# A change to a kernel

A Trainium2 kernel in raw Bass. Each change is traced through the code before it is run; then its result is given, and at the end why.

## The inputs

From the reference program:

~~~python
kernel_name = 'mk_gnn_preln_d2_gnn_r8_03b80a'
~~~

The reference program's inputs, by name, type and shape:

~~~text
x: float32 [6250, 256]
src: int32 [200000]
dst: int32 [200000]
edge_attr_16: float32 [200000, 16]
edge_type_8: int32 [200000]
L0_gnn_W1: float32 [256, 256]
L0_gnn_b1: float32 [256]
L0_gnn_W2: float32 [256, 256]
L0_gnn_b2: float32 [256]
L0_gnn_eps: float32 [1]
L1_gnn_weight: float32 [8, 256, 256]
L1_gnn_h_bias: float32 [256]
L1_gnn_loop_weight: float32 [256, 256]
~~~

## The kernel

This version passes the check below. Parts that the changes do not touch are left out, as marked.

~~~python
import concourse.bass as bass
from concourse import mybir
from contextlib import ExitStack
F32 = mybir.dt.float32
F16 = mybir.dt.float16
I32 = mybir.dt.int32
ALU = mybir.AluOpType
ACT = mybir.ActivationFunctionType
AX = mybir.AxisListType
def expected_node(e, N, E):
    return N * (e / E) ** 2
def hot_layout(N, E, regions, wd, wb):
# ... lines 13 to 69 left out
    for _ in range(40):
# ... lines 71 to 78 left out
def gnn_program(nc, x, src, dst, edge_type, W1, b1, W2, b2, eps, Wrel, rel_bias, Wloop, out):
    N, D = x.shape
    E, = src.shape
    R = Wrel.shape[0]
    P = 128
    C = D // P
    KT = 8
    GE = KT * P
    NG = -(-E // GE)
    TAIL = E - (NG - 1) * GE
    WHOLE, OVER = divmod(TAIL, P)
    NB = 2
    GB = NG // NB
    HG = GB
    HT = HG * KT
    NR = NG - HG
    SLOTS = 3
    W = 80
    NW = -(-N // W)
    NT = -(-N // P)
    LAST = (NT - 1) * P
# ... lines 100 to 109 left out
    WB = 10
    WD = 128
    WS = 16
# ... lines 113 to 115 left out
    NN = 4
    DRIFT = 40
    RING = 512
    SLACK = P
    EDGE = WS
    PRE = 2
    WIDE = GB // 16 * 16
    SQ = N // W * W + 2 * W
    QUARTER = NG // 4 * KT
    assert NG == NB * GB and WIDE < GB - 1 and WIDE % 32 == 0 and 0 < OVER < P and OVER % 32 == 0 and NCH == 4 and C == 2
    assert (NT - 1) % ST == 0 and KEYS <= 512 and W <= SLACK and NOWHERE > N + W
    REGIONS = ((0, 184, 8), (184, 250, 6), (250, 362, 4), (362, 392, 3), (392, 470, 3), (470, 666, 2), (666, 784, 1))
    bins, supers = hot_layout(N, E, REGIONS, WD, WB)
    NBIN, NSUP = len(bins), len(supers)
    DENSE = C * NA
    bin_of = [n for n, (a, z) in enumerate(bins) for _ in range(a, z)]
    super_of = [i for i, (a, z) in enumerate(supers) for _ in range(a, z)]
# ... lines 133 to 139 stand in the diff
    tiles_by, dense_by, dense_at = hot_tables(bins, supers, DENSE, NSLOT, NSLOT - 40, 2,
                                              (0.72, 0.93, 0.215, 0.22, 0.4, 0.7), 2)
    B1, W1N = 4, 16
    HG1 = 22
    HT1 = HG1 * KT
    KEYS1 = R * NA * B1
# ... lines 146 to 151 stand in the diff
    starts1 = [bins1[a][0] for a, _ in supers1]
    HOT1 = 60
    tiles1_by, dense1_by, dense1_at = hot_tables(bins1, supers1, DENSE, KT * (HOT1 + 2), KT * HOT1 - 4, 2,
# ... lines 155 to 162 left out
    for i in range(NSUP - 2):
        for piece in range(4):
            zero_at.setdefault(dense_at[i] + 1 + piece, []).append((i, piece))
    def hot_ready(j):
        for i in range(NSUP):
# ... lines 168 to 184 stand in the diff
        plan[r] = j
    order = [plan[r] for r in sorted(plan)]
    number = {j: n for n, j in enumerate(order)}
# ... lines 188 to 201 left out
    def noded_by(s):
        if s < LATE:
            return 0 if s < 0 else min(HT // NN, counted(s - 1) // NN + 2)
        return min((HT + HT1) // NN, counted(s - 1) // NN + 2)
    def evacuated_by(s):
        t = counted(s - 1)
        return bin_of[t] if t < HT + HT1 else NBIN + NBIN1
# ... lines 209 to 220 stand in the diff
        return sum(1 for j in tiles if j <= top - RING // P)
    BIN_REGIONS = ((HT1, 296, 8), (296, 392, 4), (392, 592, 4), (592, 784, 2), (784, 1128, 2),
# ... lines 223 to 246 stand in the diff
    QUIET = HOT1 + 3
# ... lines 248 to 271 stand in the diff
    msg_rows = nc.dram_tensor("msg_rows", (NT * P, R * D), F32, kind="Internal").ap()
    msg_table = msg_rows.rearrange("n (r d) -> (n r) d", r=R)
    rest_rows = nc.dram_tensor("rest_rows", (NT * P, D), F32, kind="Internal").ap()
    h1_rows = nc.dram_tensor("h1_rows", (NT * P, D), F32, kind="Internal").ap()
    msg_list = nc.dram_tensor("msg_list", (P, NG * KT), I32, kind="Internal").ap()
    dst_list = nc.dram_tensor("dst_list", (P, NG * KT), F32, kind="Internal").ap()
    with ExitStack() as ctx:
        def sb(name, shape, dt=F32):
            return ctx.enter_context(nc.sbuf_tensor(name, shape, dt))
        def sem(name):
            return ctx.enter_context(nc.semaphore(name))
        HCOLS, CCOLS = NT * D, NA * WD
        big = sb("big", [P, HCOLS + 2 * CCOLS])
        rows = sb("rows", [P, SLOTS, KT, D])
# ... lines 286 to 291 left out
        src_idx = sb("src_idx", [P, NG, KT], I32)
        local = sb("local", [P, NR, KT])
        typed = sb("typed", [P, NG, KT])
        keys = sb("keys", [P, HT])
        lows = sb("lows", [P, HT])
        base_i = sb("base_i", [1, NG], I32)
        ring_i = sb("ring_i", [1, NG], I32)
        bins_i = sb("bins_i", [1, NTB], I32)
# ... lines 300 to 314 stand in the diff
        w1 = sb("w1", [P, C, D])
# ... lines 316 to 332 left out
        hot = store[:, 0:C * HOTW].rearrange("p (c n) -> p c n", c=C)
        ring = store[:, C * HOTW:C * (HOTW + RING + SLACK)].rearrange("p (c n) -> p c n", c=C)
# ... lines 335 to 359 left out
        TCOLS = C * R * (RING + EDGE)
        typed_flat = late(0, TCOLS).rearrange("p (r n) -> p r n", r=C * R)
# ... lines 362 to 364 left out
        SCOLS = C * R * P
        front_flat = late(HCOLS + CCOLS, SCOLS).rearrange("p (r n) -> p r n", r=C * R)
# ... lines 367 to 371 left out
        out_sb = [w2[:, n] for n in range(2)]
# ... lines 373 to 401 left out
        bank = [psum[:, n] for n in range(8)]
        GATHER, COUNT, DENSED, FRONT, BACK, MSG = (0, 5), (1, 2), 3, 4, 5, (6, 7)
# ... lines 404 to 419 left out
        s_typeC = sem("s_typeC")
# ... lines 421 to 431 left out
        s_binmask = sem("s_binmask")
# ... lines 433 to 441 left out
        s_h0 = sem("s_h0")
        s_hpad = sem("s_hpad")
        s_h0st = sem("s_h0st")
        s_rows = [sem(f"s_rows{n}") for n in range(SLOTS)]
        s_onehot = sem("s_onehot")
        s_group = sem("s_group")
        s_added = sem("s_added")
        s_zero = sem("s_zero")
        s_merge = sem("s_merge")
# ... lines 451 to 456 left out
        s_super = sem("s_super")
# ... lines 458 to 480 left out
        s_apart = sem("s_apart")
        s_typehot = sem("s_typehot")
        s_key1 = sem("s_key1")
        s_bin = sem("s_bin")
        s_binned = sem("s_binned")
        s_joined = sem("s_joined")
# ... lines 487 to 494 left out
        s_rin = [sem(f"s_rin{n}") for n in range(2)]
        s_fin = sem("s_fin")
        s_out = sem("s_out")
        s_outst = [sem(f"s_outst{n}") for n in range(2)]
        s_chk = sem("s_chk")
        s_chkT = sem("s_chkT")
        s_flag = sem("s_flag")
        q_pass = [sem(f"q_pass{n}") for n in range(2)]
# ... lines 503 to 536 left out
        def _(sp):
# ... lines 538 to 589 left out
            def load_final(n):
                if n >= 2:
                    sp.wait_ge(s_out, n - 1)
                sp.dma_start(rest_in[n % 2], tile_of(rest_rows, final_order[n])).then_inc(s_rin[n % 2], 16)
            for n, (view, tiles) in enumerate(homes):
                sp.wait_ge(s_made, HT + 2 * n)
# ... lines 596 to 600 left out
            for n, f in enumerate(final_order):
                sp.wait_ge(s_out, n + 1)
                if f < NT - 1:
                    sp.dma_start(tile_of(out, f), out_sb[n % 2]).then_inc(s_outst[n % 2], 16)
                else:
                    for a, z in ((0, SPLIT), (SPLIT, LEFT)):
                        sp.dma_start(out[LAST + a:LAST + z, :], out_sb[n % 2][a:z]).then_inc(s_outst[n % 2], 16)
                if n + 2 < NT:
                    load_final(n + 2)
            sp.wait_ge(s_outst[0], 16 * (NT // 2 + 2))
            sp.wait_ge(s_outst[1], 16 * (NT // 2))
            sp.wait_ge(s_flag, 1)
            fits = sp.value_load(in_windows[0:1, 0:1], min_val=0, max_val=1)
            with sp.If(fits == 0):
                sp.wait_ge(q_zero, 1)
                for to, of in ((slow_dst, dst_list), (slow_msg, msg_list)):
                    sp.dma_start(to.rearrange("p g k -> p (g k)"), of).then_inc(q_lists, 16)
                for to, of in ((slow_wloop, Wloop.rearrange("(k p) d -> p k d", p=P)),
# ... lines 619 to 623 left out
                    sp.dma_start(to, of).then_inc(q_lists, 16)
# ... lines 625 to 639 left out
                def final(j):
                    sp.wait_ge(q_out, j + 1)
                    sp.dma_start(rest, tile_of(rest_rows, j)).then_inc(q_rin, 16)
                    sp.wait_ge(q_out, j + 2)
# ... lines 644 to 651 left out
        def _(pool):
# ... lines 653 to 663 left out
            nc.gpsimd.memset(ring, 0.0).then_inc(s_clear, 1)
            pool.wait_ge(s_listT, 12)
            nc.gpsimd.memset(cnt[:, 0], 0.0).then_inc(s_clear, 1)
            def gather(seq, g, table, of):
                b = seq % SLOTS
                former = seq - SLOTS
# ... lines 670 to 676 stand in the diff
                        in_offset=bass.IndirectOffsetOnAxis(ap=of[:, k:k + 1], axis=0),
# ... lines 678 to 693 stand in the diff
                def gather_slow(layer, table, of):
                    with pool.Fori(0, NG) as g:
                        pool.wait_ge(q_done, g + (layer * NG + 1))
                        nc.gpsimd.tensor_copy(slow_idx[:], of[:, bass.ds(g, 1), :].rearrange("p g k -> p (g k)")
# ... lines 698 to 713 left out
        def _(act):
# ... lines 715 to 777 left out
            def hide(n):
# ... lines 779 to 783 left out
                for o in range(C):
                    last = nc.scalar.activation(hidden[:, o], bank[FRONT][:, D + o * P:D + (o + 1) * P], ACT.Relu,
                                                bias=b1_c[:, o:o + 1])
# ... lines 787 to 791 left out
            def norm(n, stored=True):
                act.wait_ge(s_shift1, n + 1)
                if stored and n >= 1:
# ... lines 795 to 811 stand in the diff
                now = number[plan[r]] if r in plan else None
                was = number[plan[r - 1]] if r - 1 in plan else None
                for q in range(KT):
                    if q == 0 and was is not None:
# ... lines 816 to 822 stand in the diff
                    if q == 4 and now is not None:
                        hide(now)
                        if not is_hot(order[now]):
# ... lines 826 to 855 left out
            def free_ring(f):
                pos = f * P % RING
                if pos == 0 and f:
                    nc.scalar.copy(typed_flat[:, :, RING:RING + EDGE], zero1[:].unsqueeze(2).broadcast_to(
                        [P, C * R, EDGE])).then_inc(s_unedged, 1)
                nc.scalar.copy(typed_flat[:, :, pos:pos + P], zero1[:].unsqueeze(2).broadcast_to([P, C * R, P])
                               ).then_inc(s_free, 1)
            for r in range(ROUNDS1):
                for q in range(KT):
# ... lines 865 to 867 left out
                    for i in range(NSUP1 - 1):
                        if dense1_at[i] == KT * r + q:
                            for piece in range(4):
# ... lines 871 to 878 stand in the diff
                    if q == 1 and r - 1 in finals and finals[r - 1]:
                        act.wait_ge(s_fin, final_no[finals[r - 1]] + 1)
                        free_ring(finals[r - 1])
# ... lines 882 to 905 left out
        def _(dve):
# ... lines 907 to 911 left out
            nc.vector.memset(check[:], 0.0)
            nc.vector.memset(bound[:], 0.0)
            nc.vector.memset(first, 0.0)
            nc.vector.memset(h[96:P, NT - 1], 0.0).then_inc(s_hpad, 1)
# ... lines 916 to 923 stand in the diff
            nc.vector.tensor_copy(part_f[:], part_i).then_inc(s_iota, 1)
            dve.wait_ge(s_iota, 2)
            nc.vector.tensor_scalar(ident[:], iota_p[:], part_f[:], None, ALU.is_equal).then_inc(s_ident, 1)
            def stage_in(n, tiles):
# ... lines 928 to 1027 left out
            def offsets1(i):
# ... lines 1029 to 1032 left out
                dve.wait_ge(s_offs, NSUP + i + 1)
                nc.vector.tensor_scalar(offs1_i[:, a:z], offs1_f[:, a:z], 0.0, float(W1N - B1), ALU.max, ALU.min
                                        ).then_inc(s_offsets, 1)
            def hot_spans(row, op):
                nc.vector.tensor_reduce(check[0:1, row, 10:11], offs1_f, axis=AX.X, op=op)
                nc.vector.tensor_reduce(check[0:1, row, 11:12], starts1_f, axis=AX.X, op=op)
                nc.vector.tensor_reduce(check[0:1, row, 3:4], offs_f, axis=AX.X, op=op)
                nc.vector.tensor_reduce(check[:, row, 4:5], ahead, axis=AX.X, op=op).then_inc(s_spans, 1)
# ... lines 1041 to 1046 stand in the diff
                nc.vector.tensor_tensor(drift, drift, supers_i[:], ALU.add)
                dve.wait_ge(s_chk, 2)
                nc.vector.scalar_tensor_tensor(out=steps, in0=steps, scalar=-node_at(KT), in1=base_i[:],
                                               op0=ALU.mult, op1=ALU.add).then_inc(s_chk, 1)
# ... lines 1051 to 1057 left out
            def deferred(s):
# ... lines 1059 to 1071 left out
                if 7 <= s <= 13:
                    for i in range(3 * s - 20, min(3 * s - 17, NSUP)):
                        offsets(i)
                if 14 <= s <= 17:
# ... lines 1076 to 1082 stand in the diff
                    hot_spans(s - 19, ops[s - 19])
                if s in (21, 22):
# ... lines 1085 to 1087 left out
                if s == DEFER:
                    dve.wait_ge(s_spans, 6)
                    dve.wait_ge(s_regs, 1)
                    dve.wait_ge(s_binmask, 1)
                    dve.wait_ge(s_offsets, NSUP + NSUP1)
# ... lines 1093 to 1168 left out
            def add_front(i, joined):
# ... lines 1170 to 1176 left out
                cols = front_flat[:, :, bass.ds(at, W1N)]
                nc.vector.tensor_tensor(cols, cols, bank[DENSED1][:, 0:C * R * W1N].rearrange(
                    "p (r w) -> p r w", w=W1N), ALU.add).then_inc(s_super, 1)
            def add_super(i, merged):
                at = dve.value_load(supers_i[0:1, i:i + 1], min_val=0, max_val=HOTW - WD)
# ... lines 1182 to 1188 left out
                cols = hot[:, :, bass.ds(at, WD)]
                nc.vector.tensor_tensor(cols, cols, bank[DENSED][:, 0:C * WD].rearrange("p (c w) -> p c w", c=C),
                                        ALU.add).then_inc(s_super, 1)
            def merge(m, j, done):
                pos = j * P % RING
                dve.wait_ge(s_added, done)
                cols = hot[:, :, j * P:(j + 1) * P]
                if pos == 0:
                    nc.vector.tensor_tensor(cols, cols, ring[:, :, RING:RING + SLACK], ALU.add).then_inc(s_part, 1)
                    dve.wait_ge(s_part, sum(1 for a, k in merges.items() if k <= j and k * P % RING == 0))
                nc.vector.tensor_tensor(cols, cols, ring[:, :, pos:pos + P], ALU.add).then_inc(s_merge, 1)
            def group_one_hots(g):
                if g >= 2:
# ... lines 1202 to 1210 stand in the diff
                else:
# ... lines 1212 to 1218 stand in the diff
            def aggregate(n, j, done, parts):
                if n == 0:
# ... lines 1221 to 1226 left out
                    dve.wait_ge(s_y1, n)
                if is_hot(j):
# ... lines 1229 to 1234 stand in the diff
                    of = ring[:, :, j * P % RING:j * P % RING + P]
                if is_hot(j) or j * P % RING:
                    nc.vector.scalar_tensor_tensor(out=agg[:], in0=front, scalar=eps1[:], in1=of,
                                                   op0=ALU.mult, op1=ALU.add).then_inc(s_agg, 1)
                    return
                nc.vector.scalar_tensor_tensor(out=agg[:], in0=front, scalar=eps1[:], in1=of,
                                               op0=ALU.mult, op1=ALU.add).then_inc(s_part, 1)
                dve.wait_ge(s_part, parts)
                nc.vector.tensor_tensor(agg[:], agg[:], ring[:, :, RING:RING + SLACK], ALU.add).then_inc(s_agg, 1)
# ... lines 1244 to 1265 left out
            def biased(n):
                dve.wait_ge(s_h1, n + 1)
                nc.vector.tensor_tensor(x1[:], x1[:], bias_r[:], ALU.add).then_inc(s_x1b, 1)
            parts = sum(1 for j in merges.values() if j * P % RING == 0)
            for r in range(ROUNDS):
                now = number[plan[r]] if r in plan else None
                was = number[plan[r - 1]] if r - 1 in plan else None
                g = r - PRE
# ... lines 1274 to 1280 stand in the diff
                        merge(r, merges[r], g)
                    if q == 1 and now is not None:
# ... lines 1283 to 1296 left out
                    while n < evacuated_by(s) or t < made_by(s):
# ... lines 1298 to 1300 left out
                        if t < made_by(s):
                            make(t)
# ... lines 1303 to 1309 stand in the diff
                    dve.wait_ge(s_binned, n)
# ... lines 1311 to 1317 stand in the diff
                dve.wait_ge(s_binned, done)
                dve.wait_ge(s_clear, 3)
                dve.wait_ge(s_super, NSUP + supers_in)
                nc.vector.tensor_tensor(front_flat, front_flat, typed_flat[:, :, 0:P], ALU.add).then_inc(s_joined, 1)
            def join_edge(f, done):
                dve.wait_ge(s_binned, done)
                cols = typed_flat[:, :, 0:EDGE]
                nc.vector.tensor_tensor(cols, cols, typed_flat[:, :, RING:RING + EDGE], ALU.add).then_inc(s_edge, 1)
            def finish(n):
                dve.wait_ge(s_fin, n + 1)
                dve.wait_ge(s_rin[n % 2], 16 * (n // 2 + 1))
                if n >= 2:
                    dve.wait_ge(s_outst[n % 2], 16 * (n // 2))
# ... lines 1331 to 1337 stand in the diff
                        add_bin(n)
                    if q == 0 and r - 1 in finals:
# ... lines 1340 to 1350 stand in the diff
                            evacuate(n)
# ... lines 1352 to 1357 left out
            with dve.If(fits == 0):
                def clear_sums():
                    nc.vector.memset(sums, 0.0).then_inc(q_added, 1)
                def slow_sums(layer):
                    with dve.Fori(0, NG) as g:
                        nc.vector.tensor_scalar(window, iota_p[:, 0:W], -float(W), None, ALU.add).then_inc(q_window, 1)
                        with dve.Fori(0, NW) as w:
# ... lines 1365 to 1374 left out
                            cols = sums[:, :, bass.ds(w * W, W)]
# ... lines 1376 to 1420 left out
                def final(j):
                    nc.vector.tensor_copy(agg[:], sums[:, :, bass.ds(j * P, P)] if later(j, 1) else sums[:, :, 0:P]
                                          ).then_inc(q_agg, 1)
                    dve.wait_ge(q_fin, j + 1)
                    dve.wait_ge(q_rin, 16 * j + 16)
                    if later(j, 1):
                        dve.wait_ge(q_outst, 16 * j)
                    nc.vector.scalar_tensor_tensor(out=slow_out, in0=bank[FRONT][:, 0:D], scalar=HALF,
                                                   in1=rest, op0=ALU.mult, op1=ALU.add).then_inc(q_out, 1)
# ... lines 1430 to 1433 left out
        def _(pe):
# ... lines 1435 to 1479 left out
            def densify(d):
# ... lines 1481 to 1491 left out
                mm = nc.tensor.matmul(bank[DENSED][:, c * WD:(c + 1) * WD], h[:, a, c * P:(c + 1) * P],
# ... lines 1493 to 1495 left out
            def densify_typed(d):
                i, k = divmod(d, DENSE)
                c, a = divmod(k, NA)
                if k == 0:
                    pe.wait_ge(s_evac, NBIN + 4 * supers1[i][1])
                    if i >= 1:
                        pe.wait_ge(s_super, NSUP + i)
                    else:
                        pe.wait_ge(s_resident, 16 * len(homes))
                        pe.wait_ge(s_added, NR)
                mm = nc.tensor.matmul(bank[DENSED1][:, c * R * W1N:(c + 1) * R * W1N], h1_at[a][:, c * P:(c + 1) * P],
                                      cnt1[:, a].rearrange("p r w -> p (r w)"), start=a == 0, stop=a == NA - 1)
                if k == DENSE - 1:
# ... lines 1509 to 1525 stand in the diff
                        mm.then_inc(s_group, 1)
            def turn_h0(n, of):
# ... lines 1528 to 1548 left out
            for r in range(ROUNDS):
                now = number[plan[r]] if r in plan else None
                g = r - PRE
                for q in range(KT):
# ... lines 1553 to 1556 left out
                        first_layer(now)
# ... lines 1558 to 1565 stand in the diff
                        densify(d)
                    if s == DEFER + KT:
# ... lines 1568 to 1588 stand in the diff
                        mm.then_inc(s_bin, 1)
            def turn_h1(n, f, of, quiet):
# ... lines 1591 to 1596 left out
                if quiet:
                    pe.wait_ge(s_super, NSUP + NSUP1)
# ... lines 1599 to 1602 left out
            def final(n, f, done):
                pos = f * P % RING
                pe.wait_ge(s_turned, n + 1)
                if n >= 1:
                    pe.wait_ge(s_out, n)
                else:
                    pe.wait_ge(s_late, 48)
                for c in range(C):
                    nc.tensor.matmul(bank[FRONT][:, 0:D], h1t[:, c], wloop[:, c], start=c == 0, stop=False)
# ... lines 1612 to 1617 stand in the diff
                        pe.wait_ge(s_edge, f * P // RING)
                for c in range(C):
                    for r in range(R):
                        of = typed_sums[:, c, r, pos:pos + P] if f else front_sums[:, c, r]
                        last = nc.tensor.matmul(bank[FRONT][:, 0:D], of, wrel[:, c, r],
# ... lines 1623 to 1641 stand in the diff
                def slow_sums(layer):
# ... lines 1643 to 1695 left out
def kernel(**inputs):
# ... lines 1697 to 1702 left out
    for name in _INS:
        a = _np.ascontiguousarray(inputs[name])
        arrays[f"in_{name}_dram"] = a
        args.append(nc.dram_tensor(f"in_{name}_dram", a.shape, _mybir.dt.from_np(a.dtype), kind="ExternalInput").ap())
# ... lines 1707 to 1710 left out
~~~

## The check

Each version is built for the chip and then run in the instruction-level simulator with its race detector on. The run must end, and the outputs must be finite and agree with the reference within bounds. A version can fail by a data race, a semaphore race, a deadlock, NaN or inf, wrong values, a read of memory that it has not written, or a refusal by the build. The simulator fills memory that was never written with NaN and refuses most reads of bytes that still belong to an earlier tile. The race detector takes semaphore waits and drains, with what follows from them, as order. Queue order serves between TensorE's matmuls and transposes, except in the row-tile case below; on another engine it does not order a compute instruction's write after an earlier compute instruction's read, whatever the distance. It also counts as data races, when nothing orders them, two engines on one PSUM bank and 32-partition quadrant, reads included; two matmuls from different row tiles of one tiling mode into one bank and quadrant; and two Pool instructions in which different Q7 cores both read or both write the same 16 partitions, the cores being counted from each operand's start partition. A wait on an engine's compute instruction covers its earlier compute instructions. Most reads of SBUF or PSUM bytes last written under another tensor's name are refused, padding included.

## Change 1, to the kernel above

~~~diff
--- before.py
+++ after.py
@@ -133,7 +133,10 @@
     bin_start = [a for a, _ in bins]
     def node_at(tile):
         return expected_node(tile * P, N, E)
-    HOTW = max(int(node_at(bin_start[supers[-1][0]])) + DRIFT + WD + 2,
+    ASIDE, ASIDE1 = 2, 4
+    JOINT = int(node_at(HT)) // P
+    order0 = list(range(HG + ASIDE, NG)) + list(range(HG, HG + ASIDE))
+    HOTW = max(int(node_at((HG + ASIDE - 1) * KT)) + DRIFT + W, int(node_at(bin_start[supers[-1][0]])) + DRIFT + WD + 2,
                (int(node_at(HT) + DRIFT + WB) // P + 1) * P)
     assert HOTW >= node_at(HT) + DRIFT
     NSLOT = KT * (PRE + NR)
@@ -146,6 +149,7 @@
     KB = KEYS1 // 4
     NE1 = 3
     NR1 = NG - HG1
+    order1 = list(range(HG1 + ASIDE1, NG)) + list(range(HG1, HG1 + ASIDE1))
     REGIONS1 = ((0, 56, 8), (56, 112, 4), (112, HT1, 2))
     bins1, supers1 = hot_layout(N, E, REGIONS1, W1N, B1)
     NBIN1, NSUP1 = len(bins1), len(supers1)
@@ -168,17 +172,19 @@
             after = node_at(bin_start[supers[i + 1][0]]) if i + 1 < NSUP else node_at(HT)
             if i + 1 == NSUP or after - DRIFT >= P * (j + 1):
                 return -(-(dense_at[i] + 1) // KT)
+    def ring_ready(j):
+        for r in range(1, NR - ASIDE):
+            if node_at((HG + ASIDE + r) * KT) - DRIFT >= P * (j + 1):
+                return PRE + r
+        return PRE + NR - ASIDE
     def tail_ready(j):
-        for r in range(1, NR):
-            if node_at((HG + r) * KT) - DRIFT >= P * (j + 1):
-                return PRE + r
-        return PRE + NR
+        return PRE + NR if j == JOINT else ring_ready(j)
     def is_hot(j):
-        return P * j < node_at(HT) + DRIFT + WB
+        return j <= JOINT
     def is_tail(j):
-        return P * (j + 1) > node_at(HT) - DRIFT
+        return j >= JOINT
     plan = {}
-    for ready, j in sorted((hot_ready(j) if is_hot(j) else tail_ready(j), j) for j in range(NT)):
+    for ready, j in sorted((tail_ready(j) if is_tail(j) else hot_ready(j), j) for j in range(NT)):
         r = ready
         while r in plan:
             r += 1
@@ -209,12 +215,12 @@
     def supers_by(s):
         return dense_done(s - 1) // DENSE
     assert evacuated_by(clear_at[-1] + 2) < supers[0][1] and counted(LATE - 1) == HT
-    merges = {tail_ready(j): j for j in range(NT) if is_hot(j) and is_tail(j)}
+    merges = {ring_ready(JOINT): JOINT}
+    assert [j for j in range(NT) if is_hot(j) and is_tail(j)] == [JOINT]
     freed = [(r, j) for r in range(ROUNDS) for j in ((merges[r],) if r in merges else ()) + (
         (plan[r],) if r in plan and not is_hot(plan[r]) else ())]
     ring_tiles = [j for _, j in freed]
     assert ring_tiles == sorted(ring_tiles) and HOTW >= P * (max(merges.values()) + 1)
-    assert len(merges) == sum(1 for j in range(NT) if is_hot(j) and is_tail(j))
     assert all(max(r, tail_ready(j)) == r for r, j in plan.items() if is_tail(j))
     def ring_needs(g, tiles):
         top = int(node_at(g * KT) + DRIFT + W - 1) // P
@@ -223,24 +229,27 @@
                    (1128, 1176, 1), (1176, NG * KT, 1))
     type_bins = [(t, t + m) for a, z, m in BIN_REGIONS for t in range(a, z, m)]
     NTB = len(type_bins)
-    type_bins = [(a, z) for a, z in type_bins if a <= (NG - 1) * KT + WHOLE]
-    first_bin = [sum(1 for a, _ in type_bins if a < g * KT) for g in range(NG + 1)]
-    CALM = HG1 + HOT1 + 2
+    bin_at = {a: n for n, (a, _) in enumerate(type_bins)}
+    bins_of = [[b for b in type_bins if b[0] // KT == g and b[0] <= (NG - 1) * KT + WHOLE] for g in order1]
+    type_bins = [b for some in bins_of for b in some]
+    first_bin = [sum(len(some) for some in bins_of[:r]) for r in range(NR1 + 1)]
     bin_bank, bin_former = [], []
-    for n, (a, _) in enumerate(type_bins):
-        bin_bank.append(n % 2 if a < CALM * KT else n % 4)
+    for n in range(len(type_bins)):
+        bin_bank.append(n % 2 if n < first_bin[HOT1 + 2] else n % 4)
         bin_former.append(max((i for i in range(n) if bin_bank[i] == bin_bank[n]), default=None))
     def bin_needs(n):
+        if n >= first_bin[NR1 - ASIDE1]:
+            return 0
         top = int(node_at(type_bins[n][0]) + DRIFT + WS - 1) // P
         return max(0, top - RING // P + 1)
     def final_ready(j):
-        for r in range(1, NR1):
-            if node_at((HG1 + r) * KT) - DRIFT >= P * (j + 1):
+        for r in range(1, NR1 - ASIDE1):
+            if node_at((HG1 + ASIDE1 + r) * KT) - DRIFT >= P * (j + 1):
                 return r
-        return NR1
+        return NR1 - ASIDE1
     JOIN = final_ready(0)
     finals = {}
-    for r, j in sorted((max(final_ready(j), 0 if j else HOT1 + 2), j) for j in range(NT)):
+    for r, j in sorted((final_ready(j) if j else NR1, j) for j in range(NT)):
         while r in finals:
             r += 1
         finals[r] = j
@@ -248,24 +257,24 @@
     final_order = [finals[r] for r in sorted(finals)]
     final_no = {j: n for n, j in enumerate(final_order)}
     ROUNDS1 = max(finals) + 2
-    assert final_order[0] == 1 and sorted(final_order[k] for k in range(NT) if final_order[k]) == [
+    assert final_order[0] == 1 and final_order[-1] == 0 and finals[NR1] == 0 and sorted(final_order[k] for k in range(NT) if final_order[k]) == [
         j for j in final_order if j]
-    def typed_part(g, q):
-        tiles = tiles_of(g)
-        every = []
-        for n in range(first_bin[g], first_bin[g + 1]):
-            a, z = type_bins[n][0] - g * KT, min(type_bins[n][1] - g * KT, tiles)
-            every += [(n, c, k, k == a, k == z - 1) for c in range(C) for k in range(a, z)]
+    def typed_part(r, q):
+        g, every = order1[r], []
+        for n in range(first_bin[r], first_bin[r + 1]):
+            a, z = type_bins[n][0] - g * KT, min(type_bins[n][1] - g * KT, tiles_of(g))
+            some = [(n, c, k, k == a, k == z - 1) for c in range(C) for k in range(a, z)]
+            every += sorted(some, key=lambda mm: (mm[2], mm[1])) if r == NR1 - 1 else some
         return every[len(every) * q // KT:len(every) * (q + 1) // KT]
     def bins_after(r, q):
         r, q = (r, q - 1) if q else (r - 1, KT - 1)
         if not 0 <= r < NR1:
             return []
-        return [n for n, c, _, _, last_one in typed_part(HG1 + r, q) if c == C - 1 and last_one]
+        return [n for n, c, _, _, last_one in typed_part(r, q) if c == C - 1 and last_one]
     def tiles_of(g):
         return WHOLE + 1 if g == NG - 1 else KT
     def group_of(seq):
-        return HG + seq if seq < NR else HG1 + seq - NR
+        return order0[seq] if seq < NR else order1[seq - NR]
     def rows_count(seq):
         return 16 * sum(tiles_of(group_of(n)) for n in range(seq % SLOTS, seq + 1, SLOTS))
     h0_rows = nc.dram_tensor("h0_rows", (NT * P, D), F32, kind="Internal").ap()
@@ -300,15 +309,16 @@
         offs_i = sb("offs_i", [1, NBIN], I32)
         supers_i = sb("supers_i", [1, NSUP], I32)
         offs1_i = sb("offs1_i", [1, NBIN1], I32)
+        aside_i = sb("aside_i", [1, ASIDE], I32)
         supers1_i = sb("supers1_i", [1, NSUP1], I32)
         iota_h = sb("iota_h", [P, KEYS1], F16)
         iota_p = sb("iota_p", [P, P])
         part_f = sb("part_f", [P, 1])
         ident = sb("ident", [P, P])
         zero1 = sb("zero1", [P, 1])
-        check = sb("check", [P, 2, 12])
-        bound = sb("bound", [P, 2, 12])
-        broken = sb("broken", [P, 2, 12])
+        check = sb("check", [P, 2, 16])
+        bound = sb("bound", [P, 2, 16])
+        broken = sb("broken", [P, 2, 16])
         worst = sb("worst", [P, 2])
         slow_idx = sb("slow_idx", [P, KT], I32)
         in_windows = sb("in_windows", [1, 1], I32)
@@ -670,7 +680,7 @@
                 if 0 <= former < NR:
                     pool.wait_ge(s_group, former + 1)
                 elif former >= NR:
-                    pool.wait_ge(s_bin, first_bin[group_of(former) + 1])
+                    pool.wait_ge(s_bin, first_bin[former - NR + 1])
                 for k in range(tiles_of(g)):
                     pool.indirect_dma_start(
                         out=rows[:, b, k], out_offset=None, in_=table,
@@ -678,16 +688,16 @@
                     ).then_inc(s_rows[b], 16)
             pool.wait_ge(s_srcC, 4)
             pool.wait_ge(s_h0st, 16 * (SETS + 1))
-            for g in range(NR):
-                gather(g, HG + g, h0_rows, src_idx[:, HG + g])
+            for n, g in enumerate(order0):
+                gather(n, g, h0_rows, src_idx[:, g])
             pool.wait_ge(s_super, NSUP)
             nc.gpsimd.memset(cnt1, 0.0)
             nc.gpsimd.memset(front_flat, 0.0).then_inc(s_clear, 1)
             pool.wait_ge(s_hT, last_low)
             nc.gpsimd.memset(typed_flat, 0.0).then_inc(s_typed0, 1)
             pool.wait_ge(s_h1st, 16 * NT)
-            for g in range(HG1, NG):
-                gather(NR + g - HG1, g, h1_rows, src_idx[:, g])
+            for n, g in enumerate(order1):
+                gather(NR + n, g, h1_rows, src_idx[:, g])
             pool.wait_ge(s_flag, 1)
             fits = pool.value_load(in_windows[0:1, 0:1], min_val=0, max_val=1)
             with pool.If(fits == 0):
@@ -795,17 +805,17 @@
                     act.wait_ge(s_h1st, 16 * n)
                 nc.scalar.activation(h1[:], x1[:], ACT.Relu, bias=shift[:, 0, 0:1], scale=rstd[:, 0, 0:1]
                                      ).then_inc(s_h1, 1)
-            def typed_one_hots(g):
-                seq = NR + g - HG1
-                if seq - 2 >= NR:
-                    act.wait_ge(s_bin, first_bin[g - 1])
+            def typed_one_hots(r):
+                seq = NR + r
+                if r >= 2:
+                    act.wait_ge(s_bin, first_bin[r - 1])
                 else:
                     act.wait_ge(s_group, seq - 1)
                 for k in range(KT):
                     last = nc.scalar.activation(onehot[:, seq % 2, k], iota_p[:], ACT.Square,
-                                                bias=typed[:, g, k:k + 1], scale=-1.0)
+                                                bias=typed[:, order1[r], k:k + 1], scale=-1.0)
                 last.then_inc(s_apart, 1)
-                act.wait_ge(s_apart, g - HG1 + 1)
+                act.wait_ge(s_apart, r + 1)
                 nc.scalar.activation(onehot[:, seq % 2], onehot[:, seq % 2], ACT.Relu, bias=one1[:], scale=-1.0
                                      ).then_inc(s_typehot, 1)
             for r in range(ROUNDS):
@@ -816,7 +826,7 @@
                         norm(was)
                     if q == 2 and r == PRE + NR - 1:
                         act.wait_ge(s_typeC, 4)
-                        typed_one_hots(HG1)
+                        typed_one_hots(0)
                     if q == 2 and r in merges:
                         act.wait_ge(s_merge, sum(1 for a in merges if a <= r))
                         zero_ring(merges[r])
@@ -871,8 +881,8 @@
                                 clear_count(i, piece)
                     if q == (0 if r >= QUIET else 5) and r in finals:
                         turned(final_no[finals[r]], bank[BACK if r >= QUIET else FRONT])
-                    if q == 0 and HG1 + r + 1 < NG:
-                        typed_one_hots(HG1 + r + 1)
+                    if q == 0 and r + 1 < NR1:
+                        typed_one_hots(r + 1)
                     if q == 1 and r == JOIN:
                         act.wait_ge(s_joined, 1)
                         free_ring(0)
@@ -916,8 +926,11 @@
             dve.wait_ge(s_hpad, 1)
             nc.vector.memset(first[0:1], 1.0).then_inc(s_iota, 1)
             for n, most in ((0, W - 1), (1, W - 1), (2, W - 1), (3, WD - WB), (4, WB - 1), (5, DRIFT),
-                            (6, WS - 1), (7, WS - 1), (8, WS - 1), (9, B1 - 1), (10, W1N - B1), (11, P - W1N)):
+                            (6, WS - 1), (7, WS - 1), (8, WS - 1), (9, B1 - 1), (10, W1N - B1), (11, P - W1N), (12, P * (JOINT + 1) - 1), (13, P - 1),
+                            (14, P - WS)):
                 nc.vector.memset(bound[:, 0, n:n + 1], float(most))
+            nc.vector.memset(bound[0:1, 1, 15:16], float(P * JOINT))
+            nc.vector.memset(bound[0:1, 0, 15:16], float(N))
             dve.wait_ge(s_const, 1)
             nc.vector.tensor_copy(iota_h[:, 0:KEYS], iota_i[:, 0:KEYS])
             nc.vector.tensor_copy(iota_p[:], iota_i[:, 0:P])
@@ -1041,6 +1054,10 @@
             def drifts():
                 for i, (a, _) in enumerate(supers):
                     nc.vector.memset(drift[:, i:i + 1], -node_at(bin_start[a]))
+                for n, g in ((12, HG + ASIDE), (13, HG1 + ASIDE1), (14, HG1 + ASIDE1 - 1), (15, HG)):
+                    for row in range(2 if n == 15 else 1):
+                        nc.vector.tensor_copy(check[0:1, row, n:n + 1], base_i[:, g:g + 1])
+                nc.vector.tensor_scalar(aside_i[:], base_i[:, HG:HG + ASIDE], 0.0, float(HOTW - W), ALU.max, ALU.min)
                 nc.vector.tensor_copy(steps, iota_i[0:1, 0:NG]).then_inc(s_chk, 1)
                 dve.wait_ge(s_chk, 1)
                 nc.vector.tensor_tensor(steps, steps, steps, ALU.mult).then_inc(s_chk, 1)
@@ -1076,7 +1093,10 @@
                     for i in range(3 * s - 42, min(3 * s - 39, NSUP1)):
                         offsets1(i)
                 if s == 18:
-                    nc.vector.tensor_scalar(bins_i[:], bins_i[:], RING - 1, None, ALU.bitwise_and).then_inc(s_binmask, 1)
+                    aside = bin_at[(HG1 + ASIDE1) * KT]
+                    nc.vector.tensor_scalar(bins_i[:, aside:], bins_i[:, aside:], RING - 1, None, ALU.bitwise_and)
+                    nc.vector.tensor_scalar(bins_i[:, 0:aside], bins_i[:, 0:aside], 0.0, float(P - WS), ALU.max, ALU.min
+                                            ).then_inc(s_binmask, 1)
                 if s in (19, 20):
                     if s == 19:
                         dve.wait_ge(s_offs, NSUP + NSUP1)
@@ -1202,9 +1222,15 @@
                     dve.wait_ge(s_group, g - 1)
                 nc.vector.tensor_tensor(
                     onehot[:, g % 2, :, 0:W], steps_p.unsqueeze(1).broadcast_to([P, KT, W]),
-                    local[:, g].unsqueeze(2).broadcast_to([P, KT, W]), ALU.is_equal).then_inc(s_onehot, 1)
+                    local[:, order0[g] - HG].unsqueeze(2).broadcast_to([P, KT, W]), ALU.is_equal).then_inc(s_onehot, 1)
             def add_group(seq, zeroed):
-                at = dve.value_load(ring_i[0:1, HG + seq:HG + seq + 1], min_val=0, max_val=RING - 1)
+                aside = seq - (NR - ASIDE)
+                if aside < 0:
+                    at = dve.value_load(ring_i[0:1, order0[seq]:order0[seq] + 1], min_val=0, max_val=RING - 1)
+                else:
+                    at = dve.value_load(aside_i[0:1, aside:aside + 1], min_val=0, max_val=HOTW - W)
+                    dve.wait_ge(s_super, NSUP)
+                    dve.wait_ge(s_merge, len(merges))
                 dve.wait_ge(s_group, seq + 1)
                 if seq == 0:
                     dve.wait_ge(s_clear, 1)
@@ -1212,7 +1238,7 @@
                     dve.wait_ge(s_added, seq)
                 if zeroed:
                     dve.wait_ge(s_zero, zeroed)
-                cols = ring[:, :, bass.ds(at, W)]
+                cols = (ring if aside < 0 else hot)[:, :, bass.ds(at, W)]
                 nc.vector.tensor_tensor(cols, cols, bank[GATHER[seq % 2]][:, 0:C * W].rearrange("p (c w) -> p c w", c=C),
                                         ALU.add).then_inc(s_added, 1)
             front = bank[FRONT][:, 0:D].rearrange("p (c n) -> p c n", c=C)
@@ -1229,6 +1255,7 @@
                     dve.wait_ge(s_super, done)
                     if is_tail(j):
                         dve.wait_ge(s_merge, len(merges))
+                        dve.wait_ge(s_added, NR)
                     of = hot[:, :, j * P:(j + 1) * P]
                 else:
                     dve.wait_ge(s_added, done)
@@ -1274,7 +1301,7 @@
                 for q in range(KT):
                     s = KT * r + q
                     if q == 0 and 1 <= g <= NR:
-                        add_group(g - 1, ring_needs(HG + g - 1, ring_tiles))
+                        add_group(g - 1, ring_needs(order0[g - 1], ring_tiles))
                     for i in range(supers_by(s - 1), supers_by(s)):
                         add_super(i, sum(1 for a in merges if a < r or a == r and q > 1))
                     if q == 1 and r in merges:
@@ -1303,7 +1330,15 @@
                             t += 1
                     deferred(s)
             def add_bin(n):
-                at = dve.value_load(bins_i[0:1, n:n + 1], min_val=0, max_val=RING - 1)
+                index = bin_at[type_bins[n][0]]
+                if n < first_bin[NR1 - ASIDE1]:
+                    at = dve.value_load(bins_i[0:1, index:index + 1], min_val=0, max_val=RING - 1)
+                    of = typed_flat
+                else:
+                    at = dve.value_load(bins_i[0:1, index:index + 1], min_val=0, max_val=P - WS)
+                    dve.wait_ge(s_super, NSUP + NSUP1)
+                    dve.wait_ge(s_joined, 1)
+                    of = front_flat
                 if n == 0:
                     dve.wait_ge(s_typed0, 1)
                 else:
@@ -1311,7 +1346,7 @@
                 if bin_needs(n):
                     dve.wait_ge(s_free, bin_needs(n))
                 dve.wait_ge(s_bin, n + 1)
-                cols = typed_flat[:, :, bass.ds(at, WS)]
+                cols = of[:, :, bass.ds(at, WS)]
                 nc.vector.tensor_tensor(cols, cols, bank[bin_bank[n]][:, 0:C * P].rearrange(
                     "p (r w) -> p r w", r=C * R), ALU.add).then_inc(s_binned, 1)
             def join_front(done, supers_in):
@@ -1331,7 +1366,6 @@
                 nc.vector.scalar_tensor_tensor(out=out_sb[n % 2], in0=bank[FRONT][:, 0:D], scalar=HALF,
                                                in1=rest_in[n % 2], op0=ALU.mult, op1=ALU.add).then_inc(s_out, 1)
             for r in range(ROUNDS1):
-                g = HG1 + r
                 for q in range(KT):
                     s = LATE + KT * r + q
                     for n in bins_after(r, q):
@@ -1340,11 +1374,11 @@
                         finish(final_no[finals[r - 1]])
                     if q == 0:
                         if r in finals and finals[r] and finals[r] * P % RING == 0:
-                            join_edge(finals[r], first_bin[min(g, NG)])
+                            join_edge(finals[r], first_bin[min(r, NR1)])
                     for i in range(supers_by(s - 1), supers_by(s)):
                         add_front(i - NSUP, r > JOIN or r == JOIN and q > 1)
                     if q == 1 and r == JOIN:
-                        join_front(first_bin[g], supers_by(s) - NSUP)
+                        join_front(first_bin[r], supers_by(s) - NSUP)
                     n, t = evacuated_by(s - 1), made_by(s - 1)
                     while n < evacuated_by(s) or t < made_by(s):
                         if n < evacuated_by(s):
@@ -1509,17 +1543,19 @@
                     mm.then_inc(s_dense, 1)
                 elif c == C - 1 and any(a + 1 == NA * (n + 1) // 4 for n in range(3)):
                     mm.then_inc(s_swept, 1)
-            def scatter(seq, g, part):
-                b, tiles = seq % SLOTS, tiles_of(g)
+            def scatter(seq, part):
+                b, tiles = seq % SLOTS, tiles_of(order0[seq])
                 if 0 in part:
-                    pe.wait_ge(s_rows[b], rows_count(seq))
+                    if seq < NR - 1:
+                        pe.wait_ge(s_rows[b], rows_count(seq))
                     pe.wait_ge(s_onehot, seq + 1)
                     if seq >= 2:
                         pe.wait_ge(s_added, seq - 1)
-                    if seq == 1:
-                        pe.wait_ge(s_typeC, 4)
                 for n in part:
                     c, k = divmod(n, tiles)
+                    if seq == NR - 1:
+                        k, c = divmod(n, C)
+                        pe.wait_ge(s_rows[b], rows_count(seq) - 16 * (tiles - 1 - k))
                     mm = nc.tensor.matmul(bank[GATHER[seq % 2]][:, c * W:(c + 1) * W], rows[:, b, k, c * P:(c + 1) * P],
                                           onehot[:, seq % 2, k, 0:W], start=k == 0, stop=k == tiles - 1)
                     if n == C * tiles - 1:
@@ -1558,8 +1594,8 @@
                     if q == 5 and now is not None:
                         second_layer(now)
                     if 0 <= g < NR:
-                        all_of = C * tiles_of(HG + g)
-                        scatter(g, HG + g, range(all_of * q // KT, all_of * (q + 1) // KT))
+                        all_of = C * tiles_of(order0[g])
+                        scatter(g, range(all_of * q // KT, all_of * (q + 1) // KT))
                     for t in range(counted(s - 1), counted(s)):
                         count(t)
                     for d in range(dense_done(s - 1), dense_done(s)):
@@ -1568,21 +1604,24 @@
                         pe.wait_ge(s_chk, 6)
                         nc.tensor.matmul(bank[MSG[0]][0:1, 0:P], worst[:, 0:1], ident[:], start=True, stop=True
                                          ).then_inc(s_chkT, 1)
-            def scatter_typed(g, q):
-                seq = NR + g - HG1
+            def scatter_typed(r, q):
+                seq = NR + r
                 b = seq % SLOTS
                 if q == 0:
-                    pe.wait_ge(s_rows[b], rows_count(seq))
-                    pe.wait_ge(s_typehot, g - HG1 + 1)
-                    if seq == NR:
+                    if r < NR1 - 1:
+                        pe.wait_ge(s_rows[b], rows_count(seq))
+                    pe.wait_ge(s_typehot, r + 1)
+                    if r == 0:
                         pe.wait_ge(s_added, NR)
                         pe.wait_ge(s_evac, NBIN)
-                for n, c, k, first_one, last_one in typed_part(g, q):
+                for n, c, k, first_one, last_one in typed_part(r, q):
                     if first_one and c == 0:
                         if bin_former[n] is not None:
                             pe.wait_ge(s_binned, bin_former[n] + 1)
                         elif bin_bank[n] >= 2:
                             pe.wait_ge(s_evac, NBIN + 4 * NBIN1)
+                    if r == NR1 - 1:
+                        pe.wait_ge(s_rows[b], rows_count(seq) - 16 * (tiles_of(order1[r]) - 1 - k))
                     mm = nc.tensor.matmul(bank[bin_bank[n]][:, c * P:(c + 1) * P], rows[:, b, k, c * P:(c + 1) * P],
                                           onehot[:, seq % 2, k], start=first_one, stop=last_one)
                     if c == C - 1 and last_one:
@@ -1612,6 +1651,7 @@
                 if f == 0:
                     pe.wait_ge(s_super, NSUP + NSUP1)
                     pe.wait_ge(s_joined, 1)
+                    pe.wait_ge(s_binned, len(type_bins))
                 else:
                     pe.wait_ge(s_binned, done)
                     if pos == 0:
@@ -1623,19 +1663,18 @@
                                                 start=False, stop=c == C - 1 and r == R - 1)
                 last.then_inc(s_fin, 1)
             for r in range(ROUNDS1):
-                g = HG1 + r
                 for q in range(KT):
                     s = LATE + KT * r + q
                     if q == (0 if r >= QUIET else 4) and r in finals:
                         turn_h1(final_no[finals[r]], finals[r], bank[BACK if r >= QUIET else FRONT], r >= QUIET)
-                    if g < NG:
-                        scatter_typed(g, q)
+                    if r < NR1:
+                        scatter_typed(r, q)
                     for t in range(counted(s - 1), counted(s)):
                         count(t)
                     for d in range(dense_done(s - 1), dense_done(s)):
                         densify(d)
                 if r in finals:
-                    final(final_no[finals[r]], finals[r], first_bin[min(g, NG)])
+                    final(final_no[finals[r]], finals[r], first_bin[min(r, NR1)])
             pe.wait_ge(s_flag, 1)
             fits = pe.value_load(in_windows[0:1, 0:1], min_val=0, max_val=1)
             with pe.If(fits == 0):
~~~

### Trace

1. Hunks in order.
- Constants: ASIDE=2, ASIDE1=4, JOINT, `order0`, `order1`; HOTW may grow.
- Plan: `ring_ready` is new; `tail_ready`, `is_hot` and `is_tail` rest on JOINT; `merges` has one entry.
- Bins: `type_bins` is reordered by `order1`, `bin_at` keeps the old index, `first_bin` is indexed by round; `finals` puts tile 0 at NR1.
- `typed_part` takes a round; its last round runs k-major.
- SBUF: new `aside_i`; `check`, `bound`, `broken` grow to 16 columns.
- Pool: gathers follow `order0`, `order1`.
- ACT: `typed_one_hots(r)`.
- DVE: new bounds, copies of `base_i` into `check`, two-part masking of `bins_i`, `add_group` and `add_bin` with an aside target, one extra `s_added` wait in `aggregate`.
- PE: `scatter` and `scatter_typed` wait on `s_rows` per tile in their last round; the `s_typeC` wait at seq 1 goes; `final` for f=0 waits on every bin.
- The SP section has no hunk.

2. Sizes. REGIONS end at 784, which matches HT, so HG=98, NG=196 and NR=98. NR1=196-22=174. `order0` runs 100..195, 98, 99; `order1` runs 26..195, 22..25. The short group 195 is at seq 95, round 169 of layer 2. Both last groups (99 and 25) have 8 tiles.

3. `aside_i` is written in `drifts()` from `base_i` ahead of `tensor_copy(steps, ...).then_inc(s_chk, 1)`, and `dve.wait_ge(s_chk, 1)` follows. A wait on that increment covers the earlier DVE instructions, so the `value_load` in `add_group` at seq 96 reads landed bytes. The clamp to HOTW-W keeps `hot[:, :, bass.ds(at, W)]` inside. The read of `base_i` itself now precedes the `s_chk` 2 wait; its writer is in lines left out, so that point stays open.

4. Are the new check columns consistent? Row 0 gets bounds 12, 13, 14 and 15. Row 1 gets P*JOINT in column 15 on partition 0 only. Partitions 1..127 keep 0 in both `check` and `bound`, from the memsets waited through `s_hpad`. The writes of column 15 do not overlap the loop's columns 0..14. This closes as far as printed.

5. Can the aside adds race on `hot`? At seq 96 and 97 DVE waits `s_super` NSUP and `s_merge` 1, then `s_added` seq. The readers of `hot` tile JOINT wait `s_added` NR in `aggregate`. Tiles below JOINT are read earlier; column 15 demands base ≥ P*JOINT, so a fitting input leaves them alone by value, though how the detector treats register-held offsets is not printed. Queue order alone would not order an add after an earlier read, but hot writes and reads here pass through `s_agg`-type chains in omitted lines. It stays unproved, with no sign of failure.

6. `add_bin` in the aside range: n ≥ first_bin[170] targets `front_flat` after `s_super` NSUP+NSUP1 and `s_joined` 1. The index is `bin_at[...]`, and the low `bins_i` entries are clamped to 0..P-WS at s=18. `final` for f=0 waits `s_binned` for all bins. It closes by `pe.wait_ge(s_binned, len(type_bins))`.

7. The per-tile waits: `pe.wait_ge(s_rows[b], rows_count(seq) - 16 * (tiles - 1 - k))`. With 8 gathers in flight on one semaphore, k=0 waits for total-112. The Trainium skill's DMA page states that two DMAs in flight on one semaphore can fill each other's count, and that completion is not ordered between DMAs. So on the chip tile 0 could be read before its row lands. Whether this detector credits order among one Pool queue's gathers is not printed. It is a real suspicion for a semaphore race, of uncertain reporting.

8. The removed `pe.wait_ge(s_typeC, 4)` at seq 1 guarded bank 5, GATHER[1]. The copies out of that bank are in omitted lines; if DVE makes them before the second one-hot, `s_onehot` 2 covers it. This is undecided.

9. Layer-2 order. In the new plan `finals` places tile j≥1 at `final_ready(j)`, at most 170 plus a short collision run, and tile 0 at NR1=174. The assert demands `final_order[0] == 1`, `final_order[-1] == 0` and the rest ascending. So the order is 1, 2, ..., NT-1, 0, and tile NT-1 stands at index NT-2. Before, tile 0 was in the middle (at 62 or later) and NT-1 came at index NT-1.

10. Who depends on that index? The SP loop does: `if f < NT - 1:` issues one DMA on `s_outst[n % 2]`; otherwise two DMAs, `((0, SPLIT), (SPLIT, LEFT))`, both on `s_outst[n % 2]`. The total is NT+1 transfers. The closing waits are `sp.wait_ge(s_outst[0], 16 * (NT // 2 + 2))` and `sp.wait_ge(s_outst[1], 16 * (NT // 2))`. For even NT these would need NT+2 transfers, more than exist, and the passing version ends; so NT is odd. Even indices number NT//2+1 and odd ones NT//2, so the waits require the split tile on an even index. The old NT-1 is even.

11. Now NT-2 is odd. `s_outst[1]` receives 16*(NT//2+1), while `s_outst[0]` receives only 16*(NT//2+1), one DMA short of 16*(NT//2+2). With NT=47, for example: 24 even transfers give 384, and the wait asks for 400. Does anything else increment `s_outst[0]`? The printed increments are the two in this loop; the diff adds none. The slow path uses `q_outst`, and it lies behind this wait on SP anyway.

12. Do the DVE waits on `s_outst` still hold? `finish(n)` waits 16*(n//2) on n%2. At n=NT-1 it needs 16*(NT//2) on the even semaphore, from indices 0..NT-3, all single transfers. That is met, so every tile is issued and SP is stuck at the end.

13. Weighing. The SP wait at the tail can never be met, whatever the schedule and whether or not `fits` is 1. The partial `s_rows` waits could be reported sooner as a semaphore race, and the open points of steps 5 and 8 could be data races, but none of those is certain from the printed lines. The forecast is a hang on SP at `s_outst[0]`.

Verdict before the run: it deadlocks (chance of passing: 4 in 100).

### Result

The version failed with a semaphore race.

~~~text
SemaphoreRace: PE (I-46153) waits for semaphore $148 s_rows1 >= 4112, which can be met by Pool (I-3177) (incremented it to 4112) and also by Pool (I-3198) (incremented it to 4224): on hardware the wait may pass after either.
~~~

## Trying a fix

Step 7: at seq 97, `s_rows1` totals 33·8·16 = 4224; k=0 waits 4112, so any gather may fill it. `scatter_typed` repeats this. Full-count waits cure both; interleaved `start` flags in one bank and step 11's `s_outst` totals need mending too.

~~~diff
--- before.py
+++ after.py
@@ -265,5 +265,5 @@
             a, z = type_bins[n][0] - g * KT, min(type_bins[n][1] - g * KT, tiles_of(g))
             some = [(n, c, k, k == a, k == z - 1) for c in range(C) for k in range(a, z)]
-            every += sorted(some, key=lambda mm: (mm[2], mm[1])) if r == NR1 - 1 else some
+            every += some
         return every[len(every) * q // KT:len(every) * (q + 1) // KT]
     def bins_after(r, q):
@@ -618,6 +618,6 @@
                 if n + 2 < NT:
                     load_final(n + 2)
-            sp.wait_ge(s_outst[0], 16 * (NT // 2 + 2))
-            sp.wait_ge(s_outst[1], 16 * (NT // 2))
+            sp.wait_ge(s_outst[0], 16 * (NT // 2 + 1))
+            sp.wait_ge(s_outst[1], 16 * (NT // 2 + 1))
             sp.wait_ge(s_flag, 1)
             fits = sp.value_load(in_windows[0:1, 0:1], min_val=0, max_val=1)
@@ -1547,6 +1547,5 @@
                 b, tiles = seq % SLOTS, tiles_of(order0[seq])
                 if 0 in part:
-                    if seq < NR - 1:
-                        pe.wait_ge(s_rows[b], rows_count(seq))
+                    pe.wait_ge(s_rows[b], rows_count(seq))
                     pe.wait_ge(s_onehot, seq + 1)
                     if seq >= 2:
@@ -1554,7 +1553,4 @@
                 for n in part:
                     c, k = divmod(n, tiles)
-                    if seq == NR - 1:
-                        k, c = divmod(n, C)
-                        pe.wait_ge(s_rows[b], rows_count(seq) - 16 * (tiles - 1 - k))
                     mm = nc.tensor.matmul(bank[GATHER[seq % 2]][:, c * W:(c + 1) * W], rows[:, b, k, c * P:(c + 1) * P],
                                           onehot[:, seq % 2, k, 0:W], start=k == 0, stop=k == tiles - 1)
@@ -1609,6 +1605,5 @@
                 b = seq % SLOTS
                 if q == 0:
-                    if r < NR1 - 1:
-                        pe.wait_ge(s_rows[b], rows_count(seq))
+                    pe.wait_ge(s_rows[b], rows_count(seq))
                     pe.wait_ge(s_typehot, r + 1)
                     if r == 0:
@@ -1621,6 +1616,4 @@
                         elif bin_bank[n] >= 2:
                             pe.wait_ge(s_evac, NBIN + 4 * NBIN1)
-                    if r == NR1 - 1:
-                        pe.wait_ge(s_rows[b], rows_count(seq) - 16 * (tiles_of(order1[r]) - 1 - k))
                     mm = nc.tensor.matmul(bank[bin_bank[n]][:, c * P:(c + 1) * P], rows[:, b, k, c * P:(c + 1) * P],
                                           onehot[:, seq % 2, k], start=first_one, stop=last_one)
~~~

Full counts need every gather, so no unfinished row satisfies them. Channel-major order stops the second channel's `start` from clearing the first's written-bits mid-sum. The split tile now stands at odd index NT-2, so each `s_outst` gets NT//2 + 1 transfers, as the new waits ask. The aside groups and late tile 0 stay. The removed `s_typeC` wait on bank 5 and the adds into `hot` rest partly on unprinted lines; a pass is likelier than not. Chance of passing: 77 in 100.

The patched version passed the check.

The run confirms that full-count waits end the semaphore race; the version was not run on a chip. The patch cures the fault with more order than per-tile waits need: PE's first matmul of each layer's last group again waits for all its gathers, so that overlap and the k-major order are given up. The aside groups and the late tile 0 stay. The channel-order and `s_outst` hunks were not tested alone.

## Why change 1 failed

Among equal DMA increments, one that a `>=` wait does not count is safe only when ordered after the wait or after the increments counted. Here the increments that a partial threshold leaves out are ordered after neither, since Pool issues a last group's gathers with no wait between them. The Trainium skill's DMA page gives the hardware side: DMAs in flight on one semaphore can fill each other's count, so on a chip the sums could come out wrong. Before, each wait counted all the group's gathers, and the slot's next gathers waited on `s_group` or `s_bin`.

The trace in hindsight. Step 7 reached the cause and cited the rule, but treated the detector's verdict as unknown; step 13 then ranked it below a hang at the kernel's tail. The check lists a semaphore race among its failures, and a partial threshold over several unseparated `indirect_dma_start` calls on `s_rows[b]` is one. That wait also comes in the first layer, long before SP's closing wait.

The hang of steps 9 to 11 agrees with the printed arithmetic, but no run showed it. The patched version changes both closing `s_outst` waits to the totals that the new order gives.

No step checked the k-major order, which step 1 named for `typed_part` only; `scatter` takes it too at seq NR − 1, by `k, c = divmod(n, C)`. There, with `start=k == 0` and both c halves in one bank, the c = 1 start clears the bits of c = 0, by the skill's PSUM page. Tile 1 of c = 0 then overwrites tile 0's sum. No run showed this either; the patched version returns to c-major order in both places.

To carry over. When a full-count DMA wait is split into partial thresholds, check whether the increments that a threshold leaves out are ordered after that wait or after the increments it counts. If they are ordered after neither, order them so, give each threshold its own semaphore, or keep the wait at the full count. When an edit interleaves accumulation groups, check that no group's `start` falls inside another group's unfinished sum in the same PSUM bank and quadrant.
